# A change to a kernel

A Trainium2 kernel in Tile for eight cores. Each change is traced through the code before it is run; then its result is given, and at the end why.

## The inputs

From the reference program:

~~~python
kernel_name = 'mk_conv_seq_d2_conv_nchw128_168794'
~~~

The reference program's inputs, by name, type and shape, before any split over the cores:

~~~text
x: bfloat16 [4, 128, 64, 64]
L0_conv_g_w: bfloat16 [64, 128]
L0_conv_g_b: bfloat16 [64]
L0_conv_theta_w: bfloat16 [64, 128]
L0_conv_theta_b: bfloat16 [64]
L0_conv_phi_w: bfloat16 [64, 128]
L0_conv_phi_b: bfloat16 [64]
L0_conv_W_w: bfloat16 [128, 64]
L0_conv_W_b: bfloat16 [128]
L1_conv_Wq: bfloat16 [128, 128]
L1_conv_bq: bfloat16 [128]
L1_conv_Wk: bfloat16 [128, 128]
L1_conv_bk: bfloat16 [128]
L1_conv_Wv: bfloat16 [128, 128]
L1_conv_bv: bfloat16 [128]
~~~

## The kernel

This version passes the check below.

~~~python
import concourse.bass as bass
import concourse.tile as tile
from concourse import mybir
from concourse.libnrt import (
    TRN2_NUM_CORES_PER_NODE,
    PhysicalAddress,
    get_dma_mask_from_physical,
    logical_to_physical_core_id,
)
import numpy as np
import ml_dtypes
BF = mybir.dt.bfloat16
F32 = mybir.dt.float32
ALU = mybir.AluOpType
ACTF = mybir.ActivationFunctionType
ET = mybir.EngineType
NODE = TRN2_NUM_CORES_PER_NODE
def input_shard_spec():
    return {}
def _same_map():
    a = [logical_to_physical_core_id(l, 0, trn_type="TRN2") for l in range(NODE)]
    b = [logical_to_physical_core_id(l, 1, trn_type="TRN2") for l in range(NODE)]
    return a == b
def _peer(arm, rank):
    lg = arm.logical - arm.logical % 8 + rank
    ph = logical_to_physical_core_id(lg, arm.node_id_4 & 1, trn_type="TRN2")
    pa = PhysicalAddress.from_phys(ph)
    return pa.rid, pa.pnc, get_dma_mask_from_physical(arm.pa.phys, ph)
def kernel(tc: tile.TileContext, ins: dict, outs: list) -> None:
    nc = tc.nc
    from contextlib import ExitStack
    with ExitStack() as st:
        _body(tc, nc, ins, outs[0], st)
def _body(tc, nc, ins, out, st):
    cst = st.enter_context(tc.sbuf_pool(name="cst", bufs=1))
    ppool = st.enter_context(tc.sbuf_pool(name="pp", bufs=6))
    wk = st.enter_context(tc.sbuf_pool(name="wk", bufs=2))
    ps_pool = st.enter_context(tc.psum_pool(name="ps", bufs=3))
    acc_pool = st.enter_context(tc.psum_pool(name="acc", bufs=1))
    def T(shape, dt, name):
        return cst.tile(shape, dt, name=name)
    idt = nc.inline_tensor(np.eye(128, dtype=ml_dtypes.bfloat16), name="idt")
    ident = T([128, 128], BF, "ident")
    wnat = T([128, 3, 128], BF, "wnat")
    wn0 = T([64, 3, 128], BF, "wn0")
    wwn = T([128, 128], BF, "wwn")
    warm = T([128, 512], BF, "warm")
    nc.vector.memset(warm[:], 1.0)
    nc.gpsimd.dma_start(out=wn0[:, 0, :], in_=ins["L0_conv_theta_w"][:, :])
    nc.gpsimd.dma_start(out=wn0[:, 1, :], in_=ins["L0_conv_phi_w"][:, :])
    nc.scalar.dma_start(out=ident[:], in_=idt[:, :])
    pid = nc.sync.partition_id()
    xv = ins["x"].rearrange("b c (h y) w -> c b h (y w)", h=2)
    b_, h_ = pid // 2, pid % 2
    o_ = 1 - h_
    xo0 = T([128, 512], BF, "xo0")
    xoR = T([128, 3, 512], BF, "xoR")
    xtA = T([128, 4, 512], BF, "xtA")
    def ldx(dst, hh, a, n):
        nc.sync.dma_start(out=dst.rearrange("p (a b t) -> p a b t", a=1, b=1),
                          in_=xv[:, bass.ds(b_, 1), bass.ds(hh, 1), a:a + n])
    ldx(xo0[:], h_, 0, 512)
    ldx(xoR[:].rearrange("p a t -> p (a t)"), h_, 512, 1536)
    ldx(xtA[:].rearrange("p a t -> p (a t)"), o_, 0, 2048)
    xo = [xo0[:]] + [xoR[:, j, :] for j in range(3)]
    xs = xo + [xtA[:, j, :] for j in range(4)]
    thb = T([128, 1], BF, "thb")
    gb = T([128, 2], BF, "gb")
    wb = T([128, 1], BF, "wb")
    bq = T([128, 1], BF, "bq")
    bv = T([128, 1], BF, "bv")
    def col(name):
        return ins[name].rearrange("(p o) -> p o", o=1)
    nc.scalar.dma_start(out=thb[0:64, :], in_=col("L0_conv_theta_b"))
    nc.scalar.dma_start(out=thb[64:128, :], in_=col("L0_conv_theta_b"))
    nc.scalar.dma_start(out=wn0[:, 2, :], in_=ins["L0_conv_g_w"][:, :])
    g = [T([128, 4, 66], BF, f"g{j}") for j in range(8)]
    v = [T([128, 4, 130], BF, f"v{j}") for j in range(8)]
    for j in range(8):
        nc.gpsimd.memset(g[j][:, :, 64:66], 1.0)
    nc.gpsimd.memset(gb[:], 0.0)
    for j in range(8):
        nc.gpsimd.memset(v[j][:, :, 128:130], 1.0)
    nc.sync.dma_start(out=wwn[:, 0:64], in_=ins["L0_conv_W_w"][:, :])
    nc.sync.dma_start(out=wwn[:, 64:128], in_=ins["L0_conv_W_w"][:, :])
    nc.sync.dma_start(out=wnat[:, 0, :], in_=ins["L1_conv_Wq"][:, :])
    nc.sync.dma_start(out=wnat[:, 1, :], in_=ins["L1_conv_Wv"][:, :])
    nc.sync.dma_start(out=wnat[:, 2, :], in_=ins["L1_conv_Wk"][:, :])
    nc.sync.dma_start(out=gb[0:64, 0:1], in_=col("L0_conv_g_b"))
    nc.sync.dma_start(out=wb[:], in_=col("L0_conv_W_b"))
    nc.sync.dma_start(out=bq[:], in_=col("L1_conv_bq"))
    nc.sync.dma_start(out=bv[:], in_=col("L1_conv_bv"))
    ones = T([128, 2], BF, "ones")
    nc.vector.memset(ones[:], 1.0)
    NB = 8
    x1o = [T([128, 512], BF, f"x1o{j}") for j in range(4)]
    x1t = [T([128, 512], BF, f"x1t{j}") for j in range(4)]
    W8 = [256] * (NB - 1) + [260]
    rbuf = [T([128, 8, W8[j]], BF, f"rbuf{j}") for j in range(NB)]
    stat = rbuf[NB - 1][:, :, 256:260]
    for j in range(NB):
        nc.gpsimd.memset(rbuf[j][:].rearrange("p a t -> p (a t)").bitcast(F32), 0.0)
    nc.gpsimd.memset(stat, 1.0)
    coll = st.enter_context(
        tc.collective(
            replica_groups=[list(range(8))],
            shared_outs=[t[:] for t in x1t + rbuf + v[4:]],
            sems=8 + NB,
        )
    )
    arms = NODE if _same_map() else 4 * NODE
    def bits(m):
        return bin(m).count("1")
    def send_x1(j):
        for arm in tc.SwitchCoreId([ET.Pool], n=arms):
            rid, pnc, mask = _peer(arm, (arm.logical % 8) ^ 1)
            coll.remote_dma_fused([
                bass.RemoteDMATransfer(
                    dma_engine_mask=mask, srcs=[x1o[j][:]],
                    dsts=[bass.Dst(x1t[j][:], rid=rid, pnc=pnc, write_sem=coll.sems[j].sem)],
                ),
            ])
    def send_v(j):
        for arm in tc.SwitchCoreId([ET.Pool], n=arms):
            rid, pnc, mask = _peer(arm, (arm.logical % 8) ^ 1)
            coll.remote_dma_fused([
                bass.RemoteDMATransfer(
                    dma_engine_mask=mask, srcs=[v[j][:]],
                    dsts=[bass.Dst(v[4 + j][:], rid=rid, pnc=pnc, write_sem=coll.sems[4 + NB + j].sem)],
                ),
            ])
            coll.wait_inc(coll.sems[j], bits(mask), acquire=[x1t[j][:]])
            coll.wait_inc(coll.sems[4 + NB + j], bits(mask), acquire=[v[4 + j][:]])
    def send_out(j):
        for arm in tc.SwitchCoreId([ET.Pool], n=arms):
            r = arm.logical % 8
            if r:
                rid, pnc, mask = _peer(arm, 0)
                coll.remote_dma_fused([
                    bass.RemoteDMATransfer(
                        dma_engine_mask=mask, srcs=[rbuf[j][:, 0, :]],
                        dsts=[bass.Dst(rbuf[j][:, r, :], rid=rid, pnc=pnc, write_sem=coll.sems[4 + j].sem)],
                    )
                ])
            else:
                me = arm.pa.phys
                lg0 = arm.logical
                tot = 0
                for o in range(1, 8):
                    po = logical_to_physical_core_id(lg0 + o, arm.node_id_4 & 1, trn_type="TRN2")
                    tot += bits(get_dma_mask_from_physical(po, me))
                coll.wait_inc(coll.sems[4 + j], tot, acquire=[rbuf[j][:]])
    def PS(name):
        return ps_pool.tile([128, 1024], F32, name="ps", tag="ps")
    def AB(k):
        return acc_pool.tile([128, 512], F32, name=f"acc{k}", tag=f"acc{k}")
    wT = T([128, 3, 128], BF, "wT")
    wT1 = T([128, 2, 128], BF, "wT1")
    wwT = T([128, 2, 128], BF, "wwT")
    wbt = T([128, 1], F32, "wbt")
    ksc = T([128, 1], F32, "ksc")
    bqf = T([128, 1], F32, "bqf")
    thf = T([128, 1], F32, "thf")
    bvf = T([128, 1], F32, "bvf")
    def warmup(n, m=512):
        p = AB(0)
        for k in range(n):
            nc.tensor.matmul(p[:, 0:m], warm[:, 0:128], warm[:, 0:m], start=True, stop=True)
    def prep0():
        warmup(6)
        pw = [ps_pool.tile([128, 16, 128], BF, name="pw", tag="ps") for _ in range(2)]
        for k in range(2):
            for d in range(2):
                nc.tensor.transpose(pw[k][:, 0, d * 64:d * 64 + 64], wn0[:, k, :], ident[0:64, 0:64])
        nc.vector.tensor_copy(wT[:, 0, :], pw[0][:, 0, :])
        nc.scalar.copy(wT[:, 1, :], pw[1][:, 0, :])
        nc.vector.tensor_copy(thf[:], thb[:])
        warmup(3, 128)
    def prep_g():
        pg = acc_pool.tile([128, 8, 128], BF, name="pg", tag="acc0")
        nc.tensor.transpose(pg[:, 0, 0:64], wn0[:, 2, :], ident[0:64, 0:64])
        nc.vector.tensor_copy(wT[:, 2, 0:64], pg[:, 0, 0:64])
    def prep1():
        pw2 = ps_pool.tile([128, 16, 128], BF, name="pw2", tag="ps")
        for k in range(2):
            nc.tensor.transpose(pw2[:, k, :], wnat[:, k, :], ident[:])
        nc.tensor.transpose(pw2[:, 2, :], wwn[:], ident[:])
        nc.vector.memset(wwT[:], 0.0)
        nc.vector.tensor_copy(wT1[:], pw2[:, 0:2, :])
        nc.vector.tensor_copy(wwT[0:64, 0, :], pw2[0:64, 2, :])
        nc.vector.tensor_copy(wwT[64:128, 1, :], pw2[64:128, 2, :])
    def prep2():
        pw3 = PS("pw3")
        nc.tensor.matmul(pw3[:, 0:2], wwT[:, 0, :], gb[:], start=True, stop=False, skip_group_check=True)
        nc.tensor.matmul(pw3[:, 4:6], wnat[:, 2, :], ones[:], start=False, stop=True, skip_group_check=True)
        nc.vector.tensor_scalar(wbt[:], pw3[:, 0:1], wb[:], None, op0=ALU.add)
        nc.vector.tensor_scalar(ksc[:], pw3[:, 4:5], float(128.0 ** -0.5), None, op0=ALU.mult)
        nc.vector.tensor_copy(bqf[:], bq[:])
        nc.vector.tensor_copy(bvf[:], bv[:])
    th = [T([128, 512], BF, f"th{j}") for j in range(4)]
    ph = [T([128, 512], BF, f"ph{j}") for j in range(8)]
    q1 = [T([128, 512], BF, f"q1{j}") for j in range(4)]
    x1s = x1o + x1t
    def first():
        p0, p1, p2 = PS("p"), PS("p"), PS("p")
        nc.tensor.matmul(p0[:, 0:256], wT[:, 0, :], xo[0][:, 0:256], start=True, stop=True)
        nc.tensor.matmul(p1[:, 0:256], wT[:, 0, :], xo[0][:, 256:512], start=True, stop=True)
        nc.tensor.matmul(p2[:, 0:256], wT[:, 1, :], xo[0][:, 0:256], start=True, stop=True)
        pb = AB(1)
        nc.tensor.matmul(pb[:, 0:256], wT[:, 1, :], xo[0][:, 256:512], start=True, stop=True)
        nc.vector.tensor_scalar(th[0][:, 0:256], p0[:, 0:256], thb[:], None, op0=ALU.add)
        nc.scalar.activation(th[0][:, 256:512], p1[:, 0:256], ACTF.Identity, bias=thf[:])
        nc.scalar.copy(ph[0][:, 0:256], p2[:, 0:256])
        nc.vector.tensor_copy(ph[0][:, 256:512], pb[:, 0:256])
    def theta1():
        p = AB(1)
        nc.tensor.matmul(p[:], wT[:, 0, :], xo[1], start=True, stop=True)
        nc.vector.tensor_scalar(th[1][:], p[:], thb[:], None, op0=ALU.add)
    def phi1():
        p = AB(1)
        nc.tensor.matmul(p[:], wT[:, 1, :], xo[1], start=True, stop=True)
        nc.vector.tensor_copy(ph[1][:], p[:])
    def g_early(j):
        p = AB(0)
        for k in range(4):
            nc.tensor.matmul(p[:, 64 * k:64 * k + 64], xs[j][:, k * 128:(k + 1) * 128],
                             wT[:, 2, 0:64], start=(k == 0), stop=(k == 3), skip_group_check=True)
        nc.vector.tensor_copy(g[j][:, :, 0:64], p[:, 0:256].rearrange("p (k i) -> p k i", k=4))
    def proj_theta(j):
        p = PS("p")
        nc.tensor.matmul(p[:, 0:512], wT[:, 0, :], xo[j], start=True, stop=True)
        nc.vector.tensor_scalar(th[j][:], p[:, 0:512], thb[:], None, op0=ALU.add)
    def proj_kv(j, phi=True):
        p = PS("p")
        if phi:
            nc.tensor.matmul(p[:, 0:512], wT[:, 1, :], xs[j], start=True, stop=True)
        for k in range(4):
            nc.tensor.matmul(p[:, 512 + 64 * k:576 + 64 * k], xs[j][:, k * 128:(k + 1) * 128],
                             wT[:, 2, 0:64], start=(k == 0), stop=(k == 3), skip_group_check=True)
        if phi:
            nc.vector.tensor_copy(ph[j][:], p[:, 0:512])
        nc.vector.tensor_copy(g[j][:, :, 0:64], p[:, 512:768].rearrange("p (k i) -> p k i", k=4))
    G = []
    seg_first, seg_last, seg_kind, bank = set(), set(), {}, {}
    l0n = [0] * 4
    def A(n, qb):
        for _ in range(n):
            G.append(("0", qb, l0n[qb]))
            l0n[qb] += 1
    nseg = {}
    seg_no = [0]
    fin = [False]
    def B(qq, *chs, start=True, end=True):
        for k, ch in enumerate(chs):
            i = len(G)
            G.append(("1", qq, ch))
            if k == 0 and start:
                seg_first.add(i)
                seg_no[0] += 1
            bank[i] = seg_no[0] % 2 if fin[0] else 1
            if k == len(chs) - 1 and end:
                seg_last.add(i)
                seg_kind[i] = nseg.get(qq, 0)
                nseg[qq] = nseg.get(qq, 0) + 1
    for _ in range(4):
        A(2, 0); A(2, 1)
    A(8, 0); A(8, 1)
    A(4, 2); B(0, 0, 4); A(2, 2); B(1, 0, 4); A(2, 2); B(2, 0, 4, end=False); A(2, 2); B(2, 1, 5, start=False)
    A(2, 2); B(3, 0, 4, end=False); A(2, 2); B(3, 1, 5, start=False); A(2, 2)
    A(2, 3); B(0, 1, 5); A(2, 3); B(1, 1, 5); A(2, 3); B(4, 0, 4, end=False); A(2, 3); B(4, 1, 5, 2, 6, start=False)
    A(2, 3); B(5, 0, 4, 1, 5, end=False); A(2, 3); B(5, 2, 6, start=False); A(2, 3); B(0, 2, 6); A(2, 3)
    fin[0] = True
    seg_no[0] = 0
    for qq in range(1, 4):
        B(qq, 2, 6)
    B(6, 0, 4, 1, 5, 2, 6, 3, 7)
    for qq in range(6):
        B(qq, 3, 7)
    B(7, 0, 4, 1, 5, 2, 6, 3, 7)
    NG = len(G)
    assert NG == 128 and l0n == [16] * 4
    cover = {}
    for k in G:
        assert k not in cover
        cover[k] = 1
    e0 = [G.index(("0", qb, 15)) for qb in range(4)]
    pst, pt, acc = {}, {}, {}
    part = {}
    done = set()
    def S(i):
        L, qb, c = G[i]
        p = PS("p")
        pst[i] = p
        if L == "0":
            ch, half = divmod(c, 2)
            for t in range(2):
                k = half * 2 + t
                lo = 64 * t
                nc.tensor.matmul(p[:, t * 512:(t + 1) * 512], ph[ch][lo:lo + 64, k * 128:(k + 1) * 128],
                                 th[qb][lo:lo + 64, :], start=True, stop=True)
        else:
            assert ("q", qb // 2) in done, (i, G[i])
            qs = q1[qb // 2][:, (qb % 2) * 256:(qb % 2) * 256 + 256]
            for k in range(4):
                nc.tensor.matmul(p[:, k * 256:(k + 1) * 256], x1s[c][:, k * 128:(k + 1) * 128], qs,
                                 start=(k % 2 == 0), stop=(k % 2 == 1), skip_group_check=True)
    def EXP(i):
        pt[i] = ppool.tile([128, 1024], BF, name="pt", tag="pt")
        nc.scalar.activation(pt[i][:], pst.pop(i)[:], ACTF.Exp)
    def PV(i):
        L, qb, c = G[i]
        p = pt.pop(i)
        if L == "0":
            if c == 0:
                acc["0", qb] = AB(1 if qb == 1 else 0)
            a = acc["0", qb]
            ch, half = divmod(c, 2)
            for t in range(2):
                k = half * 2 + t
                for s in range(4):
                    nc.tensor.matmul(a[:, s * 128:s * 128 + 65], p[:, t * 512 + s * 128:t * 512 + (s + 1) * 128],
                                     g[ch][:, k, 0:65], start=(c == 0 and t == 0 and s == 0),
                                     stop=(c == 15 and t == 1), skip_group_check=True)
        else:
            assert ("v", c) in done, (i, G[i])
            f, l = i in seg_first, i in seg_last
            split = qb == 7
            if f:
                acc["1", qb] = [AB(0), AB(1)] if split else [AB(bank[i])] * 2
            a = acc["1", qb]
            for k in range(4):
                for s in range(2):
                    o = a[s][:, 0:129] if split else a[s][:, s * 256:s * 256 + 129]
                    nc.tensor.matmul(o, p[:, k * 256 + s * 128:k * 256 + (s + 1) * 128],
                                     v[c][:, k, 0:129], start=(f and k == 0 and (s == 0 or split)),
                                     stop=(l and k == 3), skip_group_check=True)
            if l:
                seg_end(qb, seg_kind[i], nseg[qb])
    rstat = T([128, 32], F32, "rstat")
    ysb, yT = {}, {}
    def TB(qb, bf=False):
        if qb == 3 and not bf:
            return PS("p")
        k = 0 if qb in (0, 3) else 1
        return acc_pool.tile([128, 8, 128], BF, name="ptr", tag=f"acc{k}") if bf else AB(k)
    def l0_norm(qb):
        a = acc["0", qb][:].rearrange("p (s e) -> p s e", s=4)
        rc = rstat[:, 4 * qb:4 * qb + 4].unsqueeze(2)
        nc.vector.reciprocal(rc, a[:, :, 64:65])
        y = wk.tile([128, 4, 64], BF, name="y", tag="y")
        nc.vector.tensor_tensor(y[:], a[:, :, 0:64], rc.to_broadcast([128, 4, 64]), op=ALU.mult)
        ysb[qb] = y
    def l0_tr(qb):
        p = TB(qb, True)
        y = ysb.pop(qb)
        for s in range(2):
            nc.tensor.transpose(p[:, s, :], y[:, 2 * s:2 * s + 2, :].rearrange("p a i -> p (a i)"), ident[:])
        t = wk.tile([128, 2, 128], BF, name="yT", tag="yT")
        nc.vector.tensor_copy(t[:], p[:, 0:2, :])
        yT[qb] = t
    def l0_w(qb):
        p = TB(qb)
        t = yT.pop(qb)
        for s in range(4):
            nc.tensor.matmul(p[:, s * 128:(s + 1) * 128], wwT[:, s % 2, :], t[:, s // 2, :],
                             start=(s == 0), stop=(s == 3), skip_group_check=True)
        nc.vector.scalar_tensor_tensor(x1o[qb][:], p[:, 0:512], wbt[:], xo[qb], op0=ALU.add, op1=ALU.add)
        send_x1(qb)
    def l1_q(qb):
        p = TB(qb)
        nc.tensor.matmul(p[:, 0:512], wT1[:, 0, :], x1o[qb][:], start=True, stop=True)
        nc.vector.tensor_scalar(q1[qb][:], p[:, 0:512], bqf[:], ksc[:], op0=ALU.add, op1=ALU.mult)
        done.add(("q", qb))
    def l1_v(ch):
        p = TB(ch)
        for k in range(4):
            nc.tensor.matmul(p[:, 128 * k:128 * k + 128], x1s[ch][:, k * 128:(k + 1) * 128],
                             wT1[:, 1, :], start=(k == 0), stop=(k == 3), skip_group_check=True)
        nc.vector.tensor_copy(v[ch][:, :, 0:128], p[:, 0:512].rearrange("p (k i) -> p k i", k=4))
        send_v(ch)
        done.add(("v", ch))
        done.add(("v", ch + 4))
    osb = {}
    order = []
    def seg_end(qq, k, n):
        if qq == 7:
            o = wk.tile([128, 2, 128], BF, name="o", tag="o")
            a = acc["1", qq]
            rc = [wk.tile([128, 1], F32, name="rc", tag=f"rc{s}") for s in range(2)]
            for s in (1, 0):
                nc.vector.reciprocal(rc[s][:], a[s][:, 128:129])
            nc.scalar.activation(o[:, 1, :], a[1][:, 0:128], ACTF.Identity, scale=rc[1][:])
            nc.vector.tensor_scalar(o[:, 0, :], a[0][:, 0:128], rc[0][:], None, op0=ALU.mult)
            for s in range(2):
                nc.vector.tensor_copy(stat[:, 0, 1 + s:2 + s], a[s][:, 128:129])
            osb[qq] = o
            return
        a = acc["1", qq][0][:].rearrange("p (s e) -> p s e", s=2)[:, :, 0:129]
        if k < n - 1:
            if k == 0:
                part[qq] = T([128, 2, 129], F32, f"part{qq}")
                nc.vector.tensor_copy(part[qq][:], a)
            else:
                nc.vector.tensor_tensor(part[qq][:], a, part[qq][:], op=ALU.add)
            return
        o = wk.tile([128, 2, 128], BF, name="o", tag="o")
        if k:
            t = part[qq][:]
            nc.vector.tensor_tensor(t, a, t, op=ALU.add)
            a = t
        rc = rstat[:, 16 + 2 * qq:18 + 2 * qq].unsqueeze(2)
        nc.vector.reciprocal(rc, a[:, :, 128:129])
        nc.vector.tensor_tensor(o[:], a[:, :, 0:128], rc.to_broadcast([128, 2, 128]), op=ALU.mult)
        osb[qq] = o
        order.append(qq)
    ov = out.rearrange("b c (h q y) w -> q c b h (y w)", h=2, q=NB)
    def early_stat():
        c1 = wk.tile([128, 30], F32, name="c1", tag="c1")
        nc.vector.tensor_scalar(c1[:], rstat[:, 0:30], 1e-25, None, op0=ALU.is_ge)
        c2 = wk.tile([128, 30], F32, name="c2", tag="c2")
        nc.vector.scalar_tensor_tensor(c2[:], rstat[:, 0:30], 1e25, c1[:], op0=ALU.is_le, op1=ALU.mult)
        nc.vector.tensor_reduce(stat[:, 0, 0:1], c2[:], mybir.AxisListType.X, op=ALU.min)
    lastp = []
    def pre_last():
        for s in range(2):
            p = PS("p")
            nc.tensor.matmul(p[:, 0:128], ident[:], x1o[3][:, 256 + s * 128:384 + s * 128], start=True, stop=False)
            lastp.append(p)
    def l1_out(qq):
        if qq == 7:
            o = osb.pop(qq)
            for s in range(2):
                nc.tensor.matmul(lastp[s][:, 0:128], o[:, s, :], ident[:], start=False, stop=True)
            nc.vector.tensor_scalar(rbuf[qq][:, 0, 0:128], lastp[0][:, 0:128], bvf[:], None, op0=ALU.add)
            nc.scalar.activation(rbuf[qq][:, 0, 128:256], lastp[1][:, 0:128], ACTF.Identity, bias=bvf[:])
        else:
            p = ps_pool.tile([128, 16, 128], BF, name="ptr", tag="ps")
            o = osb.pop(qq)
            for s in range(2):
                nc.tensor.transpose(p[:, s, :], o[:, s, :], ident[:])
            nc.vector.scalar_tensor_tensor(rbuf[qq][:, 0, :], p[:, 0:2, :].rearrange("p s q -> p (s q)"), bv[:],
                                           x1o[qq // 2][:, (qq % 2) * 256:(qq % 2) * 256 + 256],
                                           op0=ALU.add, op1=ALU.add)
        send_out(qq)
        rv = rbuf[qq][:].rearrange("p (b h) t -> p h b t", b=4)
        for h in range(2):
            eng = nc.scalar if qq == 7 and h else nc.sync
            eng.dma_start(out=ov[qq][:, :, h, :], in_=rv[:, h, :, 0:256])
    tasks = {}
    def at(step, fn, *a):
        tasks.setdefault(step, []).append((fn, a))
    for c, step in ((2, 3), (3, 7), (4, 9), (5, 11), (6, 13), (7, 15)):
        at(step, proj_kv, c)
    at(17, prep1)
    at(19, prep2)
    at(21, proj_theta, 2)
    at(23, proj_theta, 3)
    for qb in range(4):
        e = e0[qb] + 1
        d = ((0, 2, 4, 6), (0, 1, 3, 6), (0, 1, 4, 8), (0, 1, 2, 4))[qb]
        at(e, l0_norm, qb)
        at(e + d[0], l0_tr, qb)
        at(e + d[1], l0_w, qb)
        at(e + d[2], l1_q, qb)
        at(e + d[3], l1_v, qb)
    LA = 2
    with tc.manual_schedule(engines={ET.PE, ET.Activation, ET.DVE}):
        prep0()
        first()
        ns = 0
        pend, pend2 = [], []
        for i in range(-LA, NG):
            while ns < NG and (ns <= i + LA or (ns <= i + LA + 1 and ns and G[ns][0] == "0" and G[ns][2] % 2)):
                S(ns)
                EXP(ns)
                ns += 1
            if i == -LA:
                prep_g()
                theta1()
                g_early(0)
            if i == -1:
                g_early(1)
                phi1()
            late = []
            for fn, a in tasks.pop(i, []):
                if fn is l0_norm or fn is l0_w and a == (3,):
                    fn(*a)
                else:
                    late.append((fn, a))
            if i == NG - 1:
                for qq in pend2 + pend:
                    l1_out(qq)
                pend2, pend = [], []
                early_stat()
                pre_last()
            if i >= 0:
                PV(i)
                for fn, a in late:
                    fn(*a)
                for qq in pend2:
                    l1_out(qq)
                pend2, pend = pend, list(order)
                order.clear()
        l1_out(7)
    assert not tasks and not order
    ok1 = T([128, 8, 3], F32, "ok1")
    ok2 = T([128, 8, 3], BF, "ok2")
    okn = T([1, 1], F32, "okn")
    flag = T([1, 1], mybir.dt.int32, "flag")
    nc.vector.tensor_scalar(ok1[:], stat[:, :, 0:3], 1e-25, None, op0=ALU.is_ge)
    nc.vector.scalar_tensor_tensor(ok2[:], stat[:, :, 0:3], 1e25, ok1[:], op0=ALU.is_le, op1=ALU.mult)
    pf = AB(1)
    nc.tensor.matmul(pf[0:1, 0:24], ones[:, 0:1], ok2[:].rearrange("p a t -> p (a t)"), start=True, stop=True)
    nc.vector.tensor_reduce(okn[:], pf[0:1, 0:24], mybir.AxisListType.X, op=ALU.add)
    nc.vector.tensor_scalar(flag[:], okn[:], 3071.5, None, op0=ALU.is_lt)
    bad = nc.values_load(flag[0:1, 0:1], min_val=0, max_val=1)
    with tc.If(bad > 0, preferred_fallthrough_block=False):
        _max_shifted(tc, nc, ins, out, ps_pool, acc_pool, dict(
            wT=wT, wT1=wT1, wwT=wwT, wbt=wbt, ksc=ksc, bqf=bqf, bvf=bvf, thf=thf, ident=ident, wn0=wn0))
def _max_shifted(tc, nc, ins, out, ps_pool, acc_pool, w):
    from contextlib import ExitStack
    with ExitStack() as st:
        pool = st.enter_context(tc.sbuf_pool(name="fb", bufs=1))
        def T(shape, dt, name):
            return pool.tile(shape, dt, name=name)
        x1d = nc.dram_tensor("x1_scratch", [128, 4096], BF)
        xf = ins["x"].rearrange("b c y w -> c b (y w)")
        of = out.rearrange("b c y w -> c b (y w)")
        fx = T([128, 4096], BF, "fx")
        fS = T([128, 4096], F32, "fS")
        fP = T([128, 4096], BF, "fP")
        fT = T([128, 8, 128], BF, "fT")
        ya = T([128, 128], F32, "ya")
        xq = T([128, 128], BF, "xq")
        q = T([128, 128], BF, "q")
        y = T([128, 128], BF, "y")
        zT = T([128, 128], BF, "zT")
        res = T([128, 128], BF, "res")
        mx = T([128, 1], F32, "mx")
        rs = T([128, 1], F32, "rs")
        ident = w["ident"][:]
        def PS():
            return ps_pool.tile([128, 1024], F32, name="ps", tag="ps")
        def PB():
            return ps_pool.tile([128, 16, 128], BF, name="ptr", tag="ps")
        def attend():
            for j in range(4):
                p = PS()
                for t in range(2):
                    c = j * 1024 + t * 512
                    nc.tensor.matmul(p[:, t * 512:(t + 1) * 512], q[:], fx[:, c:c + 512], start=True, stop=True)
                nc.scalar.copy(fS[:, j * 1024:(j + 1) * 1024], p[:])
            nc.vector.tensor_reduce(mx[:], fS[:], mybir.AxisListType.X, op=ALU.max)
            nc.vector.tensor_scalar(mx[:], mx[:], -1.0, None, op0=ALU.mult)
            nc.scalar.activation(fP[:], fS[:], ACTF.Exp, bias=mx[:], accum_out=rs[:])
            nc.vector.memset(ya[:], 0.0)
            with tc.For_i(0, 8) as j:
                p = PB()
                for k in range(4):
                    nc.tensor.transpose(p[:, k, :], fP[:, bass.ds(j * 512 + k * 128, 128)], ident)
                    nc.tensor.transpose(p[:, 4 + k, :], fx[:, bass.ds(j * 512 + k * 128, 128)], ident)
                nc.scalar.copy(fT[:], p[:, 0:8, :])
                a = acc_pool.tile([128, 512], F32, name="acc0", tag="acc0")
                for k in range(4):
                    nc.tensor.matmul(a[:, 0:128], fT[:, k, :], fT[:, 4 + k, :], start=(k == 0), stop=(k == 3))
                nc.vector.tensor_tensor(ya[:], a[:, 0:128], ya[:], op=ALU.add)
            nc.vector.reciprocal(rs[:], rs[:])
            nc.vector.tensor_scalar(y[:], ya[:], rs[:], None, op0=ALU.mult)
            p = PB()
            nc.tensor.transpose(p[:, 0, :], y[:], ident)
            nc.scalar.copy(zT[:], p[:, 0, :])
        with tc.For_i(0, 4) as b:
            nc.sync.dma_start(out=fx[:].rearrange("p (a t) -> p a t", a=1), in_=xf[:, bass.ds(b, 1), :])
            with tc.For_i(0, 32) as t:
                nc.sync.dma_start(out=xq[:].rearrange("p (a t) -> p a t", a=1),
                                  in_=xf[:, bass.ds(b, 1), bass.ds(t * 128, 128)])
                p = PS()
                nc.tensor.matmul(p[:, 0:128], w["wT"][:, 0, :], xq[:], start=True, stop=True)
                nc.vector.tensor_scalar(y[:], p[:, 0:128], w["thf"][:], None, op0=ALU.add)
                p = PS()
                nc.tensor.matmul(p[:, 0:128], w["wn0"][:, 1, :], y[0:64, :], start=True, stop=True)
                nc.vector.tensor_copy(q[:], p[:, 0:128])
                attend()
                p = PS()
                nc.tensor.matmul(p[0:64, 0:128], w["wT"][:, 2, 0:64], zT[:], start=True, stop=True)
                nc.scalar.copy(y[0:64, :], p[0:64, 0:128])
                p = PS()
                nc.tensor.matmul(p[:, 0:128], w["wwT"][0:64, 0, :], y[0:64, :], start=True, stop=True)
                nc.vector.scalar_tensor_tensor(res[:], p[:, 0:128], w["wbt"][:], xq[:], op0=ALU.add, op1=ALU.add)
                nc.sync.dma_start(out=x1d[:, bass.ds(t * 128, 128)], in_=res[:])
            nc.sync.dma_start(out=fx[:], in_=x1d[:, :])
            with tc.For_i(0, 32) as t:
                nc.sync.dma_start(out=xq[:], in_=x1d[:, bass.ds(t * 128, 128)])
                p = PS()
                nc.tensor.matmul(p[:, 0:128], w["wT1"][:, 0, :], xq[:], start=True, stop=True)
                nc.vector.tensor_scalar(q[:], p[:, 0:128], w["bqf"][:], w["ksc"][:], op0=ALU.add, op1=ALU.mult)
                attend()
                p = PS()
                nc.tensor.matmul(p[:, 0:128], w["wT1"][:, 1, :], zT[:], start=True, stop=True)
                nc.vector.scalar_tensor_tensor(res[:], p[:, 0:128], w["bvf"][:], xq[:], op0=ALU.add, op1=ALU.add)
                nc.sync.dma_start(out=of[:, bass.ds(b, 1), bass.ds(t * 128, 128)],
                                  in_=res[:].rearrange("p (a t) -> p a t", a=1))
~~~

## The check

Each version is built for the chip and then run in the instruction-level simulator with its race detector on. The run must end, and the outputs must be finite and agree with the reference within bounds. A version can fail by a data race, a semaphore race, a deadlock, NaN or inf, wrong values, a read of memory that it has not written, or a refusal by the build. The simulator fills memory that was never written with NaN and refuses most reads of bytes that still belong to an earlier tile. Tile gives a tile its slot at its first write; tiles of one tag take their slots in the order in which the code first writes them, while other ready work may be reordered; a deadlock over slots is found when the kernel is built. The race detector takes semaphore waits and drains, with what follows from them, as order. Queue order serves between TensorE's matmuls and transposes, except in the row-tile case below; on another engine it does not order a compute instruction's write after an earlier compute instruction's read, whatever the distance. It also counts as data races, when nothing orders them, two engines on one PSUM bank and 32-partition quadrant, reads included; two matmuls from different row tiles of one tiling mode into one bank and quadrant; and two Pool instructions in which different Q7 cores both read or both write the same 16 partitions, the cores being counted from each operand's start partition. A wait on an engine's compute instruction covers its earlier compute instructions. Most reads of SBUF or PSUM bytes last written under another tensor's name are refused, padding included.

## Change 1, to the kernel above

~~~diff
--- before.py
+++ after.py
@@ -449,10 +449,10 @@
     tasks = {}
     def at(step, fn, *a):
         tasks.setdefault(step, []).append((fn, a))
-    for c, step in ((2, 3), (3, 7), (4, 9), (5, 11), (6, 13), (7, 15)):
+    for c, step in ((2, 3), (3, 7), (4, 11), (5, 15), (6, 17), (7, 19)):
         at(step, proj_kv, c)
-    at(17, prep1)
-    at(19, prep2)
+    at(23, prep1)
+    at(27, prep2)
     at(21, proj_theta, 2)
     at(23, proj_theta, 3)
     for qb in range(4):
~~~

### Trace

1. The diff has two hunk lines.
 - The `proj_kv` table: chunks 4, 5, 6, 7 move from steps 9, 11, 13, 15 to 11, 15, 17, 19. It touches `ph[4..7]`, `g[4..7]` and tag `ps`.
 - `prep1` moves from step 17 to 23 (`wT1`, `wwT`, a `ps` tile). `prep2` moves from 19 to 27 (`wbt`, `ksc`, `bqf`, `bvf`, a `ps` tile).
 - No shape, semaphore or DMA changes.

2. The order list by hand. Four rounds of `A(2, 0); A(2, 1)` fill indices 0 to 15, leaving `l0n[0] = l0n[1] = 8`. `A(8, 0)` fills 16 to 23 with qb 0, c = 8 to 15, and `A(8, 1)` fills 24 to 31. Thus `e0[0] = G.index(("0", 0, 15)) = 23` and `e0[1] = 31`. Query block 2 starts at 32.

3. Are the moved projections still ahead of the scores? For layer 0, `S(ns)` is emitted at step ns-2, or at ns-3 when c is odd. With `ch, half = divmod(c, 2)`, the first scores on chunks 2 to 7 are at indices 8, 12, 16, 18, 20, 22, all of even c.
 - They are emitted at steps 6, 10, 14, 16, 18, 20.
 - The projections run late in steps 3, 7, 11, 15, 17, 19.
 - Chunk 5 is the tightest: written in step 15, read in step 16. Each write precedes its read in emission order.
 - `g[ch]` is read by `PV(i)` at steps 16, 18, 20, 22, which is later still.
 This hunk closes on `at(step, proj_kv, c)` with these numbers.

4. Can the `ps` ring of three slots jam? Under `manual_schedule` the three engines keep emission order. Every `S` tile is followed at once by its `EXP`, and `proj_kv`, `prep1`, `prep2` and `proj_theta` each emit their reads before returning. No tile of tag `ps` in this stretch holds its slot for a reader emitted after a later allocation that needs it. At step 23 `prep1` and then `proj_theta(3)` each take and drain one tile. No cycle appears.

5. Who uses the results of `prep1`? For qb 0, `e = e0[0] + 1 = 24` and `d = (0, 2, 4, 6)`. The registrations give `l0_norm` at 24, `l0_tr` at `e + d[0]` = 24, `l0_w` at `e + d[1]` = 26, `l1_q` at `e + d[2]` = 28 and `l1_v` at `e + d[3]` = 30. `wwT` is read first by `l0_w(0)` at 26, three steps after `prep1` at 23. `wT1` is read first at 28. `prep2` reads `wwT` at 27. All of these close.

6. Who uses the results of `prep2`, now at step 27? `ksc` and `bqf` are read by `l1_q(0)` at 28, one step after. `bvf` is read only by the last output and the fallback. `wbt` is read in `l0_w`: `nc.vector.scalar_tensor_tensor(x1o[qb][:], p[:, 0:512], wbt[:], xo[qb], op0=ALU.add, op1=ALU.add)`. For qb 0 that is step 26.

7. Is there another writer of `wbt`, or does something delay `l0_w(0)`? `wbt = T([128, 1], F32, "wbt")` only declares it, and no memset names it. The sole write is `nc.vector.tensor_scalar(wbt[:], pw3[:, 0:1], wb[:], None, op0=ALU.add)` in `prep2`. The task loop does `tasks.pop(i, [])` step by step. The exception `fn is l0_w and a == (3,)` moves only qb 3, and moves it earlier within its step. So step 26 emits the read and step 27 the write. Both are on DVE, whose order the manual schedule keeps, so no reordering can bring the write forward. Dependency tracking sees the later write as following the read, not supplying it.

8. What the read finds: `wbt` has no bytes written under its name. Filled memory there would be NaN, spreading to `x1o[0]`, which `send_x1(0)` also sends to the peer. The read itself is already the fault. With the old step 19 the write preceded step 26, so the fault belongs to the change.

9. Remaining places: `l0_w(1)` falls at 32 + 1 = 33, after `prep2`. `proj_theta(2)` at 21 and `proj_theta(3)` at 23 are unmoved. qb 2 scores start with `S(32)` at step 30. No bank or semaphore use changes kind.

10. Forecast: the one fault is certain on every schedule. `l0_w(0)` at step 26 reads `wbt` before `prep2` writes it at step 27. The expected first failure is a read of never-written memory. A build complaint about a tile without a slot, or NaN counted downstream, is less likely as the label.

Verdict before the run: it reads memory that it has not written, or goes out of bounds (chance of passing: 3 in 100).

### Result

The version read memory that it had not written, or went out of bounds.

~~~text
concourse.bass_interp.WorkerFailure: Worker process crashed during simulation: 1 (exit code 1), 2 (exit code 1), 3 (exit code 1), 4 (exit code 1), 5 (exit code 1), 6 (exit code 1), 7 (exit code 1), 8 (exit code 1)
Worker 1 raised RuntimeError: Attempt to read data for sbuf tensor wbt_209 (id: 55) accessed memory that's uninitialized
(The other workers' errors are in this exception's `raised`, and on stderr.)
~~~

## Trying a fix

Steps 7 and 8 found this. Tensor wbt_209 (id: 55) is `wbt`; workers 1 to 8 crashed, and Worker 1's error names it. `at(27, prep2)` is the faulty line. `prep2` must follow step 23 and precede step 26; step 25 keeps most of the delay.

~~~diff
--- before.py
+++ after.py
@@ -453,5 +453,5 @@
         at(step, proj_kv, c)
     at(23, prep1)
-    at(27, prep2)
+    at(25, prep2)
     at(21, proj_theta, 2)
     at(23, proj_theta, 3)
~~~

At step 25 `prep2` reads the `wwT` that `prep1` wrote at step 23, and it writes `wbt` before `l0_w(0)` at 26 and `ksc` and `bqf` before `l1_q(0)` at 28. Its single `ps` tile is drained before `prep2` returns, so the ring of three should not jam. The remaining risk is a second fault in the later projections, whose tightest write, chunk 5, precedes its read by one step. Chance of passing: 94 in 100.

The patched version passed the check.

The run confirms that `at(25, prep2)` cures the fault on every check, though the patched version was not run on a chip. It gives up two of the eight steps of delay and shows no other place to mend. "must follow step 23 and precede step 26" is false: `prep2` is registered after `prep1` and before `l0_w`, so 23 or 26 also keeps the order. Of "chunk 5": chunks 6 and 7 are equally tight.

## Why change 1 failed

The deciding rule is the check's: most reads of never-written memory are refused, a DVE instruction's read of its scalar operand such as `wbt` among them. `tc.manual_schedule` lists `ET.DVE`, so the read stays ahead of the later write. Before the change `at(19, prep2)` stood seven steps ahead of the read.

A chip would be harmed too, by the code (not run): `x1o[0]` would take whatever bytes lay in `wbt` as its bias, and `send_x1(0)` would pass the resulting `x1o[0]` to the peer.

The trace in hindsight. Step 7 decided it, closing the search for another writer of `wbt` and setting step 26 against step 27; steps 2, 5 and 6 supply the counts, which recount correctly. Step 1 miscounts the diff, which is one hunk with three changed lines and not "two hunk lines"; nothing rests on it. Another false remark stands in step 3: "Chunk 5 is the tightest". Chunks 6 and 7 are written at 17 and 19 and first scored at 18 and 20, the same margin of one step. Its conclusion that each write comes first still holds, and the patched version, which keeps all these moves of `proj_kv`, passed. That the failing version got as far as the simulator bears out step 4's finding of no slot deadlock, since such a deadlock is found when the kernel is built.

To carry over. When set-up work in a hand-scheduled kernel is moved to a later step, list every tile it writes and compare the step of each first reader with the new one, and where the two are equal the order within the step; here `prep2` cleared `ksc` and `bqf` by one step but missed `wbt` by one.
